# A change to a kernel

A Trainium2 kernel in raw Bass. Each change is traced through the code before it is run; then its result is given, and at the end why.

## The inputs

The reference program's inputs, by name, type and shape:

~~~text
x: float32 [50000, 64]
src: int32 [25000]
dst: int32 [25000]
edge_type_8: int32 [25000]
edge_weight: float32 [25000]
L0_gnn_W_msg: float32 [128, 64]
L0_gnn_b_msg: float32 [64]
L0_gnn_W_upd: float32 [128, 64]
L0_gnn_b_upd: float32 [64]
L1_gnn_W: float32 [64, 64]
L1_gnn_b: float32 [64]
L2_gnn_task_embedding: float32 [64]
L2_gnn_Wq: float32 [64, 64]
L2_gnn_bq: float32 [64]
L2_gnn_Wk: float32 [64, 64]
L2_gnn_bk: float32 [64]
L2_gnn_Wv: float32 [64, 64]
L2_gnn_bv: float32 [64]
L2_gnn_ek_tab: float32 [8, 64]
L2_gnn_ev_tab: float32 [8, 64]
L2_gnn_es_tab: float32 [8, 4]
L2_gnn_eg_tab: float32 [8, 4]
L2_gnn_Wo: float32 [64, 64]
L2_gnn_bo: float32 [64]
L2_gnn_ln1_g: float32 [64]
L2_gnn_ln1_b: float32 [64]
L2_gnn_W1: float32 [64, 128]
L2_gnn_b1: float32 [128]
L2_gnn_W2: float32 [128, 64]
L2_gnn_b2: float32 [64]
L2_gnn_ln2_g: float32 [64]
L2_gnn_ln2_b: float32 [64]
L2_gnn_Wf: float32 [64, 128]
L2_gnn_bf: float32 [128]
L3_gnn_t: float32 [1]
~~~

## The kernel

This version passes the check below. Parts that the changes do not touch are left out, as marked.

~~~python
import numpy as np
import concourse.bass as bass
from concourse import mybir
from contextlib import ExitStack
F32 = mybir.dt.float32
BF16 = mybir.dt.bfloat16
I32 = mybir.dt.int32
ALU = mybir.AluOpType
ACT = mybir.ActivationFunctionType
AX = mybir.AxisListType
P = 128
NODES, EDGES, C = 50000, 25000, 64
NH, HD, NET, FF = 4, 16, 8, 128
G = 28
J = 4
# ... lines 16 to 43 left out
    for _ in range(N_SUB):
# ... lines 45 to 56 left out
def allocate(nc, ctx, net):
    def sb(name, shape, dt=F32):
        return ctx.enter_context(nc.sbuf_tensor(name, shape, dt))
    net.ident = sb("ident", [P, P])
    net.identb = sb("identb", [P, P], BF16)
    net.negidentb = sb("negidentb", [P, P], BF16)
    net.ones = sb("ones", [1, P])
    net.eps = sb("eps", [P, 1])
    net.w_ends = sb("w_ends", [P, P])
    net.b_msg = sb("b_msg", [P, C])
    net.w_upd = sb("w_upd", [P, C])
    net.w_lin = sb("w_lin", [P, P])
    net.wq = sb("wq", [P, C])
    net.wk = sb("wk", [C, C])
    net.wv = sb("wv", [C, CV])
    net.bq = sb("bq", [P, 1])
    net.tabs = sb("tabs", [3 * NET, C + 2 * CV], BF16)
    net.tab_k, net.tab_v, net.tab_l = net.tabs[:, 0:C], net.tabs[:, C:C + CV], net.tabs[:, C + CV:C + 2 * CV]
    net.head_sum = sb("head_sum", [P, CV])
    net.w_out = sb("w_out", [P, P])
    net.w1 = sb("w1", [P, FF])
    net.b1 = sb("b1", [FF, 1])
    net.w2 = sb("w2", [FF, C])
    net.norms = sb("norms", [P, 4, C])
    net.bias_parts = sb("bias_parts", [3, 4, J, C], BF16)
    net.ones3 = sb("ones3", [3, P], BF16)
    net.dst_end = sb("dst_end", [P, TILES], I32)
def prepare(nc, net):
    d = net.dram
    with ExitStack() as ctx:
        ctx.callback(nc.all_engine_barrier)
        def sb(name, shape, dt=F32):
            return ctx.enter_context(nc.sbuf_tensor(name, shape, dt))
# ... lines 90 to 116 left out
        ps = ctx.enter_context(nc.psum_tensor("ps_gate", [P, 512], F32))
# ... lines 118 to 130 left out
        with nc.Block() as block:
            loads = [
# ... lines 133 to 136 left out
                (net.b_msg[:, :], d["L0_gnn_b_msg"][None, :].to_broadcast([P, C])),
# ... lines 138 to 143 left out
                (bk[:, :], d["L2_gnn_bk"][None, :].to_broadcast([NET, C])),
                (bv[:, :], d["L2_gnn_bv"][None, :].to_broadcast([NET, C])),
# ... lines 146 to 155 left out
                (net.norms[:, 0, :], d["L2_gnn_ln1_g"][None, :].to_broadcast([P, C])),
                (net.norms[:, 1, :], d["L2_gnn_ln1_b"][None, :].to_broadcast([P, C])),
                (net.norms[:, 2, :], d["L2_gnn_ln2_g"][None, :].to_broadcast([P, C])),
                (net.norms[:, 3, :], d["L2_gnn_ln2_b"][None, :].to_broadcast([P, C])),
# ... lines 160 to 172 left out
            def _(pe):
                pe.wait_ge(loaded, all_loaded)
                nc.tensor.matmul(ps[0:1, 0:2 * C], task[:, :], wf[:, :], start=True, stop=True).then_inc(film_done, 1)
# ... lines 176 to 185 left out
            def _(v):
# ... lines 187 to 191 left out
                v.wait_ge(loaded, all_loaded)
                nc.vector.tensor_copy(net.identb[:, :], net.ident[:, :])
                nc.vector.tensor_scalar(net.negidentb[:, :], net.ident[:, :], NEG, None, ALU.mult)
                nc.vector.memset(net.wv[:, C:CV], 0.0)
                nc.vector.memset(net.eps[:, :], EPS)
                nc.vector.memset(types[:, 2 * C:C + CV], 1.0)
                nc.vector.tensor_tensor(types[:, 0:C], ek[:, :], bk[:, :], ALU.add)
                nc.vector.tensor_tensor(types[:, C:2 * C], ev[:, :], bv[:, :], ALU.add)
                v.wait_ge(film_done, 1)
                nc.vector.tensor_tensor(gb[:, :], ps[0:1, 0:2 * C], bf_row[:, :], ALU.add).then_inc(gb_ready, 1)
                v.wait_ge(tanh_done, 1)
                nc.vector.tensor_scalar(gate[:, :], gate[:, :], 0.5, 1.0, ALU.mult, ALU.add).then_inc(gate_ready, 1)
                v.drain()
                nc.vector.tensor_tensor(gated[:, :], bo_row[:, :], gate[:, :], ALU.mult)
                v.drain()
                nc.vector.tensor_tensor(rows[:, 2, :], gated[:, :], gb[:, C:2 * C], ALU.add)
                nc.vector.tensor_tensor(rows[:, 3, :], rows[:, 3, :], a1_row[:, :], ALU.add)
                v.wait_ge(up_bias_done, 1)
                nc.vector.tensor_tensor(net.b1[:, :], net.b1[:, :], ps3[:, 0:1], ALU.add)
                nc.vector.tensor_scalar(net.w1[:, :], net.w1[:, :], g1[:, :], None, ALU.mult)
                v.wait_ge(spread_done, 1)
                for half in (slice(0, C), slice(C, P)):
                    nc.vector.tensor_tensor(net.w_out[half, half], wo[half, :], ps2[half, 0:C], ALU.mult)
                left = rows
                for i in range(3):
                    v.drain()
                    nc.vector.tensor_copy(parts[i][:, :, :], left[:, :, :])
                    v.drain()
                    nc.vector.tensor_copy(repeated[i][:, :, :, :], parts[i][:, :, :].unsqueeze(2).to_broadcast([1, 4, J, C]))
                    nc.vector.tensor_tensor(rest[:, :, :], left[:, :, :], parts[i][:, :, :], ALU.subtract)
                    left = rest
                v.wait_ge(log_done, 1)
                nc.vector.tensor_scalar(leg[:, :], leg[:, :], -10.0, 10.0, ALU.max, ALU.min)
                v.drain()
                nc.vector.tensor_tensor(es[:, :], es[:, :], leg[:, :], ALU.add)
                v.drain()
                nc.vector.tensor_copy(types[:, C + CV:2 * C + CV].rearrange("e (h d) -> e h d", d=HD),
                                      es[:, :].unsqueeze(2).to_broadcast([NET, NH, HD]))
                nc.vector.tensor_copy(types[:, 2 * C + CV:], es[:, :])
                left = types
                for i in range(3):
                    v.drain()
                    nc.vector.tensor_copy(type_parts[i][:, :], left[:, :])
                    v.drain()
                    nc.vector.tensor_tensor(type_rest[:, :], left[:, :], type_parts[i][:, :], ALU.subtract)
# ... lines 237 to 242 stand in the diff
    with ExitStack() as ctx:
        ctx.callback(nc.all_engine_barrier)
        def sb(name, shape, dt=F32):
            return ctx.enter_context(nc.sbuf_tensor("p_" + name, shape, dt))
        def ps(name, shape):
            return ctx.enter_context(nc.psum_tensor("p_" + name, shape, F32))
        def sem(name):
            return stage_semaphore(nc, ctx, "p_" + name)
        nodes = [sb(f"nodes{i}", [HALF, 2, P], I32) for i in range(2)]
        lanes = [sb(f"lanes{i}", [HALF, 2, P], I32) for i in range(2)]
        rows = [sb(f"rows{i}", [HALF, 2, P], I32) for i in range(2)]
        rows_f = [sb(f"rows_f{i}", [HALF, 2, P]) for i in range(2)]
        lane_f = sb("lane_f", [HALF, 2, P])
        lane_b = sb("lane_b", [HALF, 2, P], BF16)
        tile_f = sb("tile_f", [HALF, 2, P])
        weight = sb("weight", [HALF, 2, P])
        cols = [sb(f"cols{i}", [P, BLOCKS], I32) for i in range(2)]
        cols_f = [sb(f"cols_f{i}", [P, BLOCKS]) for i in range(3)]
        dst_f = sb("dst_f", [HALF, 2, P])
        previous = sb("previous", [HALF, 2, 2], I32)
        edge_tile = sb("edge_tile", [HALF, 2, 2], I32)
        finish_at = sb("finish_at", [HALF, 2, 2])
        numbers = sb("numbers", [P, ITEMS])
        blocks = sb("blocks", [HALF, 2])
        past = [sb(f"past{h}", [HALF, ITEMS]) for h in range(2)]
        inside = [sb(f"inside{h}", [HALF, ITEMS]) for h in range(2)]
        ones_f = sb("ones_f", [HALF, P])
        block_of = sb("block_of", [P, ITEMS])
        tile_of = sb("tile_of", [P, ITEMS])
        lane_of = sb("lane_of", [P, ITEMS])
        lots = sb("lots", [1, LOTS, PLAN], I32)
        first_of = sb("first_of", [1, LOTS + 1], I32)
        none = sb("none", [1, 4], I32)
        turned = [ps(f"turned{i}", [P, 2, 256]) for i in range(2)]
        turned_weight = ps("turned_weight", [P, 512])
        spread_block = ps("spread_block", [P, 2, 512])
        spread_dst = ps("spread_dst", [P, 2, 512])
        names = ("loaded", "rows_ready", "turned_done", "cols_ready", "past_ready", "spread_done", "items_ready", "stored")
        loaded, rows_ready, turned_done, cols_ready, past_ready, spread_done, items_ready, stored = map(sem, names)
        parts = (slice(0, 512), slice(512, ITEMS))
        with nc.Block() as block:
            @block.sync
            def _(sp):
                for tile, column in ((nodes[0], net.dram["src"]), (nodes[1], net.dram["dst_ext"][1:1 + EP])):
                    sp.dma_start(tile[:, :, :], column.rearrange("(h b e) -> b h e", h=2, e=P)).then_inc(loaded, 16)
# ... lines 288 to 293 left out
                sp.dma_start(net.dst_rows[0:1].unsqueeze(0), none[:, 0:1]).then_inc(stored, 16)
                sp.dma_start(net.dst_rows[1 + EP:4 + EP].unsqueeze(0), none[:, 0:3]).then_inc(stored, 16)
# ... lines 296 to 324 left out
            def _(v):
# ... lines 326 to 356 left out
                for n, part in enumerate(parts):
                    wide = part.stop - part.start
                    nc.vector.tensor_scalar(block_of[:, part], spread_block[:, n, 0:wide], float(BLOCKS - 1), None, ALU.min)
                v.drain()
                nc.vector.tensor_tensor(tile_of[:, :], numbers[:, :], block_of[:, :], ALU.subtract)
                v.drain()
                for n, part in enumerate(parts):
                    wide = part.stop - part.start
                    nc.vector.scalar_tensor_tensor(lane_of[:, part], tile_of[:, part], float(-P), spread_dst[:, n, 0:wide], ALU.mult, ALU.add)
                block_in, tile_in = (row[0:1, 0:LOTS * LOT].rearrange("o (g q) -> o g q", q=LOT) for row in (block_of, tile_of))
                nc.vector.tensor_copy(lots[:, :, 0:LOT], block_in)
                nc.vector.tensor_tensor(lots[:, :, LOT:2 * LOT], tile_in, tile_in[:, :, 0:1].to_broadcast([1, LOTS, LOT]), ALU.subtract)
                nc.vector.tensor_copy(first_of[:, :], tile_of[0:1, 0:ITEMS:LOT])
                v.drain()
                nc.vector.tensor_scalar(lots[:, :, CHUNK_AT + 1], lots[:, :, LOT - 1], 2, None, ALU.logical_shift_right)
                v.drain()
                nc.vector.tensor_scalar(lots[:, :, CHUNK_AT], lots[:, :, CHUNK_AT + 1], 1.0, None, ALU.add)
                v.drain()
                v.sem_inc(items_ready, 1)
                v.wait_ge(turned_done, 1)
                nc.vector.tensor_copy(cols_f[0][:, :], turned[0][:, 0, 0:BLOCKS])
                nc.vector.tensor_copy(cols_f[1][:, :], turned[0][:, 1, 0:BLOCKS])
                nc.vector.tensor_copy(cols_f[2][:, :], turned_weight[:, 0:BLOCKS])
                nc.vector.tensor_copy(cols[1][:, :], turned[1][:, 0, 0:BLOCKS])
                v.drain()
                nc.vector.scalar_tensor_tensor(cols[0][:, :], cols_f[0][:, :], float(TILES), cols_f[1][:, :], ALU.mult, ALU.add)
                v.drain()
                v.sem_inc(cols_ready, 1)
def first_norm(nc, net):
    with ExitStack() as ctx:
        ctx.callback(nc.all_engine_barrier)
        def sb(name, shape, dt=F32):
            return ctx.enter_context(nc.sbuf_tensor("n_" + name, shape, dt))
        def ps(name):
            return ctx.enter_context(nc.psum_tensor("n_" + name, [P, 512], F32))
        def sem(name):
            return stage_semaphore(nc, ctx, "n_" + name)
        X = [sb(f"x{s}", [P, G, C]) for s in range(2)]
        XC = [sb(f"xc{s}", [P, G, C]) for s in range(2)]
        SQ = [sb(f"sq{s}", [P, G, C]) for s in range(2)]
        H = [sb(f"h{s}", [P, G, C]) for s in range(2)]
        FS = [sb(f"fs{s}", [P, G, C]) for s in range(2)]
        FD = [sb(f"fd{s}", [P, G, C]) for s in range(2)]
        zt = [sb(f"zt{b}", [P, 2 * P]) for b in range(2)]
        mean = [sb(f"mean{s}", [P, G]) for s in range(2)]
# ... lines 402 to 407 stand in the diff
        names = ("centred", "squared", "var_ready", "rstd_ready", "normed", "turned", "zt_ready", "mm_done", "src_out", "dst_out", "pe_turn")
        centred, squared, var_ready, rstd_ready, normed, turned, zt_ready, mm_done, src_out, dst_out, pe_turn = map(sem, names)
        LAST = SUPER - 1
        def at(t, d):
            return 2 * t + d, d % 2, t + d // 2
        def end_rows(b, which):
            return po[b][:, :, 0:2 * P].rearrange("p h (r e c) -> p r h e c", r=2, e=2)[:, :, :, which, :]
        def four(tile, i):
            return tile[:, i * J:(i + 1) * J, :].rearrange("p (r h) c -> p r h c", h=2)
        with nc.Block() as block:
            @block.sync
            def _(sp):
                def load(c):
                    sp.dma_start(X[c[1]][:, :, :], rows_of(net.x_in, c[0], G)).then_inc(loaded[c[1]], 16)
                def store_h(c):
                    sp.wait_ge(normed, c[0] + 1)
                    sp.dma_start(rows_of(net.h0, c[0], G), H[c[1]][:, :, :]).then_inc(stored_h[c[1]], 16)
                def store_ends(c):
                    sp.wait_ge(src_out, SUBS * (c[0] + 1))
                    sp.dma_start(rows_of(net.from_src, c[0], G), FS[c[1]][:, :, :]).then_inc(stored_e[c[1]], 16)
                    sp.wait_ge(dst_out, SUBS * (c[0] + 1))
                    sp.dma_start(rows_of(net.from_dst, c[0], G), FD[c[1]][:, :, :]).then_inc(stored_e[c[1]], 16)
                def next_load(c, after):
                    sp.wait_ge(centred, c[0] + 1)
                    load(after)
                load(at(0, 0))
                load(at(0, 1))
                next_load(at(0, 0), at(0, 2))
                store_h(at(0, 0))
                with sp.Fori(0, SUPER // 2 - 2) as t:
                    for d in (1, 2):
                        next_load(at(t, d), at(t, d + 2))
                        store_ends(at(t, d - 1))
                        store_h(at(t, d))
                next_load(at(0, LAST - 2), at(0, LAST))
                for d in range(LAST - 2, LAST + 1):
                    store_ends(at(0, d - 1))
                    store_h(at(0, d))
                store_ends(at(0, LAST))
                for s in range(2):
                    sp.wait_ge(stored_h[s], 16 * (SUPER // 2))
                    sp.wait_ge(stored_e[s], 32 * (SUPER // 2))
            @block.vector
            def _(v):
                def spread(x):
                    return x.unsqueeze(2).to_broadcast([P, G, C])
# ... lines 454 to 475 left out
                def from_dst(c, subs):
                    r, s, h = c
                    for i in subs:
                        if i == 0:
                            v.wait_ge(stored_e[s], 32 * h)
                        v.wait_ge(src_out, SUBS * r + i + 1)
                        bias = net.b_msg[:, :].unsqueeze(1).unsqueeze(1).to_broadcast([P, 2, 2, C])
                        nc.vector.tensor_tensor(four(FD[s], i), end_rows((s + i) % 2, 1), bias, ALU.add).then_inc(dst_out, 1)
                def step(c, done):
                    for part, subs in ((total, (0,)), (centre, (1, 2)), (variance, (3, 4)), (scale, (5, 6))):
                        if c is not None:
                            part(c)
                        if done is not None:
                            from_dst(done, subs)
                step(at(0, 0), None)
                with v.Fori(0, SUPER // 2 - 1) as t:
                    for d in (1, 2):
                        step(at(t, d), at(t, d - 1))
                step(at(0, LAST), at(0, LAST - 1))
                step(None, at(0, LAST))
            @block.tensor
            def _(pe):
                def turn(c, i, start):
                    r, s, h = c
                    q, b = SUBS * r + i, (s + i) % 2
                    if not (start and i < 2):
                        pe.wait_ge(zt_ready, q - 1)
                    pe.sem_inc(pe_turn, 1)
                    for n in range(2):
                        first = i * J + 2 * n
                        last = nc.tensor.transpose(pt[b][:, n * P:(n + 1) * P],
                                                   H[s][:, first:first + 2, :].rearrange("p j c -> p (j c)"), net.ident[:, :])
                    last.then_inc(turned, 1)
                def step(c, start=False):
                    r, s, h = c
                    pe.wait_ge(normed, r + 1)
                    turn(c, 0, start)
                    for i in range(SUBS):
                        q, b = SUBS * r + i, (s + i) % 2
                        if i + 1 < SUBS:
                            turn(c, i + 1, start)
                        pe.wait_ge(zt_ready, q + 1)
                        if not (start and i < 2):
                            pe.wait_ge(dst_out, q - 1)
                        pe.sem_inc(pe_turn, 1)
                        for j in range(J):
                            half, pair = slice(j % 2 * C, (j % 2 + 1) * C), j // 2
# ... lines 523 to 528 stand in the diff
                    step(at(t, 2))
                step(at(0, LAST))
            @block.scalar
            def _(act):
                def square(c):
                    r, s, h = c
                    act.wait_ge(centred, r + 1)
                    nc.scalar.activation(SQ[s][:, :, :], XC[s][:, :, :], ACT.Square, scale=C ** -0.5).then_inc(squared, 1)
                def root(c):
                    r, s, h = c
                    act.wait_ge(var_ready, r + 1)
                    nc.scalar.activation(rstd[s][:, :], rstd[s][:, :], ACT.Sqrt, bias=net.eps[:, :]).then_inc(rstd_ready, 1)
                def turn_copy(c, i, start):
                    r, s, h = c
                    q, b = SUBS * r + i, (s + i) % 2
                    act.wait_ge(turned, q + 1)
                    if not (start and i < 2):
                        act.wait_ge(mm_done, q - 1)
                    nc.scalar.activation(zt[b][:, :], pt[b][:, 0:2 * P], ACT.Copy).then_inc(zt_ready, 1)
                def from_src(c, i):
                    r, s, h = c
                    q, b = SUBS * r + i, (s + i) % 2
                    if i == 0:
                        act.wait_ge(stored_e[s], 32 * h)
                    act.wait_ge(mm_done, q + 1)
                    nc.scalar.activation(four(FS[s], i), end_rows(b, 0), ACT.Copy).then_inc(src_out, 1)
                def step(c, done, start=False):
                    if done is not None:
                        turn_copy(done, 0, start)
                    for i in range(SUBS):
                        if done is not None:
                            if i + 1 < SUBS:
                                turn_copy(done, i + 1, start)
                            from_src(done, i)
                        if i == 1 and c is not None:
                            square(c)
                        elif i == 3 and c is not None:
                            root(c)
                step(at(0, 0), None)
                step(at(0, 1), at(0, 0), True)
                with act.Fori(0, SUPER // 2 - 1) as t:
                    for d in (2, 3):
                        step(at(t, d), at(t, d - 1))
                step(None, at(0, LAST))
def lot_items(nc, pe, plan, g):
    row = plan[0:1, g * PLAN:g * PLAN + 2 * LOT]
    _, at = nc.values_load_multi_w_load_instructions(row, engines=(nc.tensor.engine,), min_val=0, max_val=BLOCKS - 1,
                                                     skip_runtime_bounds_check_because="the plan is clamped where it is made")
    chunks = pe.value_load(plan[0:1, g * PLAN + CHUNK_AT:g * PLAN + CHUNK_AT + 1], min_val=1, max_val=CHUNKS)
    return at[0:LOT], [u.with_bounds(min_val=0, max_val=LOT - 1) for u in at[LOT:2 * LOT]], chunks
def edge_sums(nc, net, layer, sums):
# ... lines 580 to 582 left out
    with ExitStack() as ctx:
        ctx.callback(nc.all_engine_barrier)
        def sb(name, shape, dt=F32):
            return ctx.enter_context(nc.sbuf_tensor(n + name, shape, dt))
# ... lines 587 to 595 left out
        nothing = sb("nothing", [3, LOT * (C + 1)], BF16)
        ps = [ctx.enter_context(nc.psum_tensor(f"{n}ps{s}", [P, 512], F32)) for s in range(2)]
# ... lines 598 to 605 left out
        with nc.Block() as block:
# ... lines 607 to 654 left out
            def _(v):
# ... lines 656 to 663 left out
                def one_hots(g, s, start=False):
                    if not start:
                        v.wait_ge(multiplied, g - 1)
                    nc.vector.tensor_tensor(hot[s][:, :, :], lane[:, LOT * g:LOT * (g + 1)].unsqueeze(2).to_broadcast([P, LOT, P]),
                                            numbers[:, :].unsqueeze(1).to_broadcast([P, LOT, P]), ALU.is_equal).then_inc(hot_ready, 1)
                def place(g, s):
# ... lines 670 to 672 left out
                    nc.vector.tensor_tensor(here, ps[s][:, 0:LOT * wide].rearrange("p (u c) -> p u c", c=wide), here, ALU.add)
# ... lines 674 to 682 left out
            def _(pe):
# ... lines 684 to 686 left out
                for g in range(LOTS):
                    s = g % 2
                    pe.wait_ge(placed, g + 1)
                    nc.tensor.matmul(ps[s][:, 0:LOT * wide], net.ones3[:, :], nothing[:, 0:LOT * wide], start=True, stop=False)
# ... lines 691 to 693 left out
                    by_slot = ps[s][:, 0:LOT * wide].rearrange("p (u c) -> p u c", c=wide)
# ... lines 695 to 702 left out
def attention_sums(nc, net):
    with ExitStack() as ctx:
        ctx.callback(nc.all_engine_barrier)
        def sb(name, shape, dt=F32):
            return ctx.enter_context(nc.sbuf_tensor("a_" + name, shape, dt))
        def ps(name):
            return ctx.enter_context(nc.psum_tensor("a_" + name, [P, 512], F32))
# ... lines 710 to 733 left out
        pt, pg, pq, pk, pv, pl, pr = map(ps, (
# ... lines 735 to 746 left out
        with nc.Block() as block:
            @block.sync
            def _(sp):
                def load(c, s):
# ... lines 751 to 754 left out
                    sp.dma_start(etype[s][:, :], net.etype[bass.ds(c * CH, CH)].unsqueeze(0).to_broadcast([T3, CH])).then_inc(loaded[s], 16)
# ... lines 756 to 785 left out
            def _(pe):
                def turn(t, s):
# ... lines 788 to 791 left out
                    for j in range(J):
                        last = nc.tensor.transpose(pt[:, j:CH:J], ends[s][:, j, :], net.ident[:, :])
# ... lines 794 to 802 left out
                def project(t, s):
# ... lines 804 to 813 left out
                    for j in range(J):
                        last = nc.tensor.matmul(pg[0:CV, j:CH:J], fresh[s][:, j:j + 1].to_broadcast([P, CV]),
# ... lines 816 to 845 left out
            def _(act):
                def copies(t, s):
# ... lines 848 to 850 left out
                    nc.scalar.activation(feat[:, :], pt[:, :], ACT.Copy).then_inc(feat_ready, 1)
# ... lines 852 to 883 left out
            def _(v):
# ... lines 885 to 920 left out
                def divide(t, s):
# ... lines 922 to 929 left out
                    for j in range(J):
                        last = nc.vector.tensor_tensor(
                            out[s][:, j, :].rearrange("p (h d) -> p h d", d=HD),
                            sums_rows[:, j, 0:C].rearrange("p (h d) -> p h d", d=HD),
                            dsum[:, j, :].unsqueeze(2).to_broadcast([P, NH, HD]), ALU.mult)
# ... lines 935 to 938 left out
                types(0, 0, True)
                make_flags(0, 0)
                products(0, 0)
                types(0, 1, True)
                make_flags(0, 1)
                softmax(0, 0)
                sums(0, 0)
                products(0, 1)
                with v.Fori(0, LAST) as t:
                    for s in range(2):
                        types(t + 1, s)
                        make_flags(t + 1, s)
                        softmax(t + s, 1 - s)
                        sums(t + s, 1 - s)
                        products(t + 1, s)
                        divide(t, s)
                softmax(LAST, 1)
                sums(LAST, 1)
                divide(LAST, 0)
                divide(LAST, 1)
def node_update(nc, net, layer, sums=None):
    n = f"u{layer}_"
    TURNS = J if layer == 0 else J // 2
    aggw = C + 1 if layer == 0 else C
    hw = C + 1 if layer == 1 else C
    with ExitStack() as ctx:
        ctx.callback(nc.all_engine_barrier)
        def sb(name, shape, dt=F32):
            return ctx.enter_context(nc.sbuf_tensor(n + name, shape, dt))
        def ps(name):
            return ctx.enter_context(nc.psum_tensor(n + name, [P, 512], F32))
        def sem(name):
            return stage_semaphore(nc, ctx, n + name)
        X = [sb(f"x{s}", [P, G, C]) for s in range(2)]
        if layer:
            A = [sb(f"a{s}", [P, G, C]) for s in range(2)]
        Z = [sb(f"z{s}", [P, G, P if layer == 0 else hw]) for s in range(2)]
        if layer == 2:
            T = [sb(f"t{s}", [P, G, C]) for s in range(2)]
        H = [sb(f"h{s}", [P, G, C if layer == 1 else C + 1]) for s in range(2)]
        chains = 2 if layer == 2 else 1
        XC = [sb(f"xc{n}", [P, G, C]) for n in range(chains)]
        SQ = [sb(f"sq{n}", [P, G, C]) for n in range(chains)]
        mean = [sb(f"mean{n}", [P, G]) for n in range(chains)]
        rstd = [sb(f"rstd{n}", [P, G]) for n in range(chains)]
# ... lines 984 to 991 stand in the diff
        names = ("z_ready", "turned", "zt_ready", "mm_done", "evacuated", "inputs_used", "normed", "pe_turn")
        (z_ready, turned, zt_ready, mm_done, evacuated, inputs_used, normed, pe_turn) = map(sem, names)
        if layer == 0:
            inv_count = [sb(f"inv_count{s}", [P, G]) for s in range(2)]
            dinv = [sb(f"dinv{s}", [P, G]) for s in range(2)]
            deg_ready, dinv_ready = map(sem, ("deg_ready", "dinv_ready"))
            earlier_lane = sb("earlier_lane", [P, P])
            all_lanes = sb("all_lanes", [P, P])
            edges_of = sb("edges_of", [P, TILES])
            upto = sb("upto", [P, TILES])
            ones_t = sb("ones_t", [P, TILES])
            has_edge = sb("has_edge", [P, TILES])
            in_tile, of_tile = ps("in_tile"), ps("of_tile")
            lanes_loaded, edges_copied, edges_summed = map(sem, ("lanes_loaded", "edges_copied", "edges_summed"))
        if layer == 2:
            Y = [sb(f"y{s}", [P, G, C]) for s in range(2)]
            TG = [sb(f"tg{s}", [P, G, C]) for s in range(2)]
            node_end = sb("node_end", [P, SUPER, G])
            ends_loaded = sem("ends_loaded")
            u = [sb(f"u{b}", [FF, 2, CH // 2]) for b in range(2)]
            pf = [ctx.enter_context(nc.psum_tensor(f"{n}pf{b}", [P, 2, 512], F32)) for b in range(2)]
            loaded_x = [sem(f"loaded_x{s}") for s in range(2)]
            gathered = [[sem(f"gathered{s}_{i}") for i in range(SUBS)] for s in range(2)]
            up_done, gelu_done, t_ready, tg_ready, tail_ready = map(
                sem, ("up_done", "gelu_done", "t_ready", "tg_ready", "tail_ready"))
        weight = (net.w_upd, net.w_lin, net.w_out)[layer]
        x_in = (net.x_in, net.x1, net.x2)[layer]
        h_in = (net.h0, net.h1d, net.h2)[layer]
        x_out = (net.x1, net.x2, net.out)[layer]
        h_out = (net.h1d, net.h2, net.term0)[layer]
        LAST = SUPER - 1
        in_loads = 2 if layer < 2 else 1
        def summed(number, columns=slice(0, C)):
            return sums[:, bass.ds(G * number, G), columns]
        def at(t, d):
            return 2 * t + d, d % 2, t + d // 2
        def attend_phase(j):
            return (2 * j[0] - 1, 1)
        def mlp_phase(j):
            return (2 * j[0] + 2, 0)
        FIRST_PHASE, LAST_PHASE = (0, 0), (2 * LAST + 1, 1)
        with nc.Block() as block:
            @block.sync
            def _(sp):
                def load(c):
# ... lines 1037 to 1087 left out
                            sp.wait_ge(inputs_used, at(t, d + 2)[0] + 1)
                            load(at(t, d + 4))
                            swap_x(t, d)
                    for d in (LAST - 3, LAST - 2):
                        swap_x(0, d)
                    for d in (LAST - 1, LAST):
                        sp.wait_ge(tail_ready, d + 1)
                        store_h(at(0, d))
                        store_x(at(0, d), X)
                for s in range(2):
                    sp.wait_ge(stored_x[s], 16 * (SUPER // 2))
                    sp.wait_ge(stored_h[s], 16 * (SUPER // 2))
            @block.tensor
            def _(pe):
                def turn(source, phase, i, start):
                    q, b = phase[0] * SUBS + i, (phase[1] + i) % 2
                    if not start or i > 1:
                        pe.wait_ge(zt_ready, q - 1)
                    pe.sem_inc(pe_turn, 1)
                    per = J // TURNS
                    for n in range(TURNS):
                        first = i * J + n * per
                        last = nc.tensor.transpose(pt[b][:, n * P:(n + 1) * P],
                                                   source[:, first:first + per, :].rearrange("p j c -> p (j c)"), net.ident[:, :])
                    last.then_inc(turned, 1)
                def set_bias(b, which):
                    nc.tensor.matmul(po[b][:, 0:J * C], net.ones3[:, :],
                                     net.bias_parts[:, which, :, :].rearrange("k j c -> k (j c)"), start=True, stop=False)
                def products(source, phase, start=False, ready=None):
                    if ready is not None:
                        ready(0)
                    turn(source, phase, 0, start)
                    for i in range(SUBS):
                        q, b = phase[0] * SUBS + i, (phase[1] + i) % 2
                        if i + 1 < SUBS:
                            if ready is not None:
                                ready(i + 1)
                            turn(source, phase, i + 1, start)
                        pe.wait_ge(zt_ready, q + 1)
                        if not start or i > 1:
                            pe.wait_ge(evacuated, q - 1)
                        pe.sem_inc(pe_turn, 1)
                        width = J * C // TURNS
                        set_bias(b, layer)
                        for n in range(TURNS):
# ... lines 1133 to 1138 stand in the diff
                    def up(i):
                        b = (phase[1] + i) % 2
                        pe.wait_ge(zt_ready, phase[0] * SUBS + i + 1)
                        pe.sem_inc(pe_turn, 1)
                        for half in range(2):
# ... lines 1144 to 1149 stand in the diff
                        pe.wait_ge(evacuated, phase[0] * SUBS + i - 1)
                        pe.sem_inc(pe_turn, 1)
                        set_bias(b, 3)
                        for j in range(J):
                            half, pair = j % 2, j // 2
# ... lines 1155 to 1160 stand in the diff
                    for i in range(SUBS):
                        if i + 1 < SUBS:
                            up(i + 1)
                        if i + 2 < SUBS:
                            turn(T[s], phase, i + 2, False)
                        down(i)
                if layer == 0:
                    pe.wait_ge(lanes_loaded, 16)
# ... lines 1169 to 1174 stand in the diff
                        products((Z if layer == 0 else A)[c[1]], (c[0], c[1]), start)
                    step(at(0, 0), True)
                    with pe.Fori(0, SUPER // 2 - 1) as t:
                        step(at(t, 1))
                        step(at(t, 2))
                    step(at(0, LAST))
                else:
                    def attend(c, phase, start=False):
                        def ready(i):
                            pe.wait_ge(gathered[c[1]][i], 16 * J * (c[2] + 1))
                        products(A[c[1]], phase, start, ready)
                    attend(at(0, 0), FIRST_PHASE, True)
                    attend(at(0, 1), attend_phase(at(0, 1)))
                    mlp(at(0, 0), mlp_phase(at(0, 0)))
                    with pe.Fori(0, SUPER // 2 - 1) as t:
                        for d in (2, 3):
                            attend(at(t, d), attend_phase(at(t, d)))
                            mlp(at(t, d - 1), mlp_phase(at(t, d - 1)))
                    mlp(at(0, LAST), LAST_PHASE)
            @block.scalar
            def _(act):
                def copy(phase, i, start, after_up=False):
                    q, b = phase[0] * SUBS + i, (phase[1] + i) % 2
                    act.wait_ge(turned, q + 1)
                    if not after_up and (not start or i > 1):
                        act.wait_ge(mm_done, q - 1)
                    nc.scalar.activation(zt[b][:, :], pt[b][:, 0:TURNS * P], ACT.Copy).then_inc(zt_ready, 1)
                def gelu(c, phase, i):
                    q, b = phase[0] * SUBS + i, (phase[1] + i) % 2
                    act.wait_ge(up_done, c[0] * SUBS + i + 1)
                    act.wait_ge(mm_done, q - 1)
                    nc.scalar.activation(u[b][:, :, :], pf[b][:, :, 0:CH // 2], ACT.Gelu, bias=net.b1[:, :]).then_inc(gelu_done, 1)
                def square(r, n=0):
                    act.wait_ge(centred[n], r + 1)
                    nc.scalar.activation(SQ[n][:, :, :], XC[n][:, :, :], ACT.Square, scale=C ** -0.5).then_inc(squared[n], 1)
                def root(r, n=0):
                    act.wait_ge(var_ready[n], r + 1)
                    nc.scalar.activation(rstd[n][:, :], rstd[n][:, :], ACT.Sqrt, bias=net.eps[:, :]).then_inc(rstd_ready[n], 1)
                def degree_root(c):
                    act.wait_ge(deg_ready, c[0] + 1)
                    nc.scalar.activation(dinv[c[1]][:, :], dinv[c[1]][:, :], ACT.Sqrt).then_inc(dinv_ready, 1)
                if layer < 2:
                    def step(c, before=None, after=None):
                        for i in range(SUBS):
                            copy((c[0], c[1]), i, before is None)
# ... lines 1220 to 1276 left out
            def _(v):
                def spread(x):
                    return x.unsqueeze(2).to_broadcast([P, G, C])
                def channels(x):
                    return x.unsqueeze(1).to_broadcast([P, G, C])
# ... lines 1282 to 1454 left out
            def _(pool):
                if layer < 2:
                    with pool.Fori(0, SUPER // 2) as t:
                        for s in range(2):
                            pool.wait_ge(loaded[s], 16 * in_loads * (t + 1))
                            if layer == 0:
                                pool.wait_ge(deg_ready, 2 * t + s + 1)
                                nc.gpsimd.tensor_tensor(Z[s][:, :, C:P], summed(2 * t + s),
                                                        inv_count[s][:, :].unsqueeze(2).to_broadcast([P, G, C]), ALU.mult).then_inc(z_ready, 1)
                            else:
                                nc.gpsimd.tensor_tensor(A[s][:, :, :], summed(2 * t + s), Z[s][:, :, C:C + 1].to_broadcast([P, G, C]), ALU.mult)
                                pool.drain()
                                nc.gpsimd.tensor_tensor(A[s][:, :, :], A[s][:, :, :], Z[s][:, :, 0:C], ALU.add).then_inc(z_ready, 1)
                else:
                    def channels(which):
                        return net.norms[:, which, :].unsqueeze(1).to_broadcast([P, G, C])
# ... lines 1471 to 1493 left out
def sort_by_source(nc, net):
    with ExitStack() as ctx:
        ctx.callback(nc.all_engine_barrier)
        def sb(name, shape, dt=F32):
            return ctx.enter_context(nc.sbuf_tensor("s_" + name, shape, dt))
        def ps(name):
            return ctx.enter_context(nc.psum_tensor("s_" + name, [P, 512], F32))
# ... lines 1501 to 1507 left out
        earlier = sb("earlier", [P, SET * P])
# ... lines 1509 to 1542 left out
        histogram, smaller = ps("histogram"), ps("smaller")
        counts = [ps(f"counts{s}") for s in range(2)]
        starts_of = [ps(f"starts_of{q}") for q in range(SET)]
# ... lines 1546 to 1557 left out
        with nc.Block() as block:
            @block.sync
            def _(sp):
# ... lines 1561 to 1563 left out
                def load_rows(g):
                    part = slice(g * SET * P, (g + 1) * SET * P)
                    sp.dma_start(key_row[g % 2][:, :], net.src_key[part].unsqueeze(0).to_broadcast([P, SET * P])).then_inc(row_loaded[g % 2], 16)
                    sp.dma_start(lane_row[g % 2][:, :], net.src_lane[part].unsqueeze(0).to_broadcast([P, SET * P])).then_inc(row_loaded[g % 2], 16)
# ... lines 1568 to 1573 left out
                for later in net.lists:
                    sp.dma_start(later.src[0:1].unsqueeze(0), minus[:, :]).then_inc(filled, 16)
# ... lines 1576 to 1599 left out
            def _(v):
# ... lines 1601 to 1613 left out
                def one_hots(g):
                    to_lane, to_tile = hots_of(g)
                    nc.vector.tensor_tensor(to_lane, lane_of[:, SET * g:SET * (g + 1)].unsqueeze(2).to_broadcast([P, SET, P]),
                                            iota[:, 0:P].unsqueeze(1).to_broadcast([P, SET, P]), ALU.is_equal)
# ... lines 1618 to 1703 left out
            def _(pe):
# ... lines 1705 to 1715 left out
                for g in range(SETS):
# ... lines 1717 to 1719 left out
                    if g + 1 < SETS:
# ... lines 1721 to 1723 left out
                        nc.tensor.matmul(counts[1 - s][:, 0:TILES], net.identb[:, :], start_hi[s][:, :], start=True, stop=False)
                        nc.tensor.matmul(counts[1 - s][:, 0:TILES], net.identb[:, :], start_lo[s][:, :], start=False, stop=False)
# ... lines 1726 to 1745 left out
def diffuse(nc, net):
# ... lines 1747 to 1749 left out
    with ExitStack() as ctx:
        ctx.callback(nc.all_engine_barrier)
        def sb(name, shape, dt=F32):
            return ctx.enter_context(nc.sbuf_tensor("d_" + name, shape, dt))
        def ps(name):
            return ctx.enter_context(nc.psum_tensor("d_" + name, [P, 512], F32))
# ... lines 1756 to 1758 left out
        before = sb("before", [P, P], BF16)
# ... lines 1760 to 1816 left out
        pt, pk, pr, pc, pl = ps("pt"), ps("pk"), ps("pr"), ps("pc"), ps("pl")
# ... lines 1818 to 1893 left out
        def all_steps(engine, one_step, length, tail, join=nothing):
# ... lines 1895 to 1910 left out
        def steps(engine, name, begin, finish, tail, join=nothing, chunks=step_chunks):
# ... lines 1912 to 1925 left out
        with nc.Block() as block:
            @block.sync
            def _(sp):
                for dst, src in ((before_f, "c_before"), (ratios, "c_ratios"), (pos0, "c_pos0"), (row0, "c_row0"), (slots, "c_slots")):
                    sp.dma_start(dst[:, :], net.dram[src][:, :]).then_inc(loaded, 16)
                sp.dma_start(tcol[:, :], net.dram["L3_gnn_t"][None, :].to_broadcast([P, 1])).then_inc(loaded, 16)
# ... lines 1932 to 1950 left out
                def tail(n):
                    now = net.lists[1 - SPLIT % 2]
                    for i in range(2):
                        sp.dma_start(tail_rsrc[:, i:i + 1], now.src[1 + i:1 + i + P].unsqueeze(1)).then_inc(tail_loaded, 16)
                    sp.dma_start(tail_idx[:, :], now.idx[1:1 + P].unsqueeze(1)).then_inc(tail_loaded, 16)
                    sp.dma_start(tail_rw[:, :], now.w[1:1 + P].unsqueeze(1)).then_inc(tail_loaded, 16)
                def finish(parity, first, c, s, n):
# ... lines 1958 to 1964 left out
                    sp.dma_start(then.src[bass.ds(at + 1, CH)].unsqueeze(0), kept[s][SRC:SRC + 1, :]).then_inc(passed_on[s], 16)
                    sp.dma_start(then.idx[bass.ds(at + 1, CH)].unsqueeze(0), kept_i[s][IDX:IDX + 1, :]).then_inc(passed_on[s], 16)
                    sp.dma_start(then.w[bass.ds(at + 1, CH)].unsqueeze(0), kept[s][WEIGHT:WEIGHT + 1, :]).then_inc(passed_on[s], 16)
# ... lines 1968 to 2018 left out
            def _(pe):
                pe.wait_ge(set_up, 1)
                def finish(parity, first, c, s, n):
# ... lines 2022 to 2026 left out
                    for j in range(J):
                        nc.tensor.matmul(pk[0:W, j:CH:J], keep[:, j:j + 1].to_broadcast([P, W]), net.identb[:, :], start=True, stop=True)
                    for j in range(J):
                        last = nc.tensor.transpose(pt[0:W, j:CH:J], prod[:, j, :], net.ident[:, :])
# ... lines 2031 to 2043 left out
                def tail(n):
                    pe.wait_ge(diags_ready, 1)
                    nc.tensor.matmul(pt[:, 0:P], ones_f[:, :], tail_diag[0][:, :], start=True, stop=True)
# ... lines 2047 to 2053 left out
                    nc.tensor.matmul(pt[:, 0:C], same_src[:, :], total[:, :], start=True, stop=True).then_inc(summed, 1)
                steps(pe, "pe", nothing, finish, tail)
            @block.scalar
            def _(act):
                def finish(parity, first, c, s, n):
                    k = n.read(n.total)
                    act.wait_ge(spread, k + 1)
                    nc.scalar.activation(turned[:, :], pt[0:W, :], ACT.Copy).then_inc(moved, 1)
# ... lines 2062 to 2079 left out
            def _(v):
# ... lines 2081 to 2095 left out
                def finish(parity, first, c, s, n):
# ... lines 2097 to 2119 left out
                    nc.vector.tensor_tensor(prod[:, :, 0:C], near[s][:, :, 0:C], wl[:, :].unsqueeze(2).to_broadcast([P, J, C]),
# ... lines 2121 to 2167 left out
                def tail():
# ... lines 2169 to 2184 left out
                    nc.vector.tensor_scalar(tail_end_of[:, :], pt[:, 0:P], row0[:, 1:2], None, ALU.is_equal)
# ... lines 2186 to 2196 left out
                    nc.vector.tensor_copy(tail_out[:, :], pt[:, 0:C]).then_inc(tail_out_ready, 1)
# ... lines 2198 to 2234 left out
    net = Net()
    net.dram = dram
    net.x_in, net.etype, net.out = dram["x"], dram["etype"], out
    def table(name, rows, cols, dt=F32):
        return nc.dram_tensor(name, [rows, cols], dt, kind="Internal").ap()
    net.h0 = table("h0", NP, C)
    net.h1d = table("h1d", NP, C + 1)
    net.h2 = table("h2", NP, C)
    net.x1 = table("x1", NP, C)
    net.x2 = table("x2", NP, C)
    net.from_src = table("from_src", NP, C)
    net.from_dst = table("from_dst", NP, C)
    net.src_cols = table("src_cols", P, BLOCKS, I32)
    net.dst_cols = table("dst_cols", P, BLOCKS, I32)
    net.item_lane = table("item_lane", P, ITEMS)
    net.lot_plan = table("lot_plan", 1, LOTS * PLAN, I32)
    net.lot_first = table("lot_first", 1, LOTS + 1, I32)
    net.src_rows = nc.dram_tensor("src_rows", [EP], I32, kind="Internal").ap()
    net.dst_rows = nc.dram_tensor("dst_rows", [EP + 4], I32, kind="Internal").ap()
    net.flows = table("flows", NP, C)
    net.attended = table("attended", 1 + EP, C)
    net.term0 = table("term0", NP, C + 1)
    net.terms = [table(f"terms{p}", EP + 2 * CH, C + 1) for p in range(2)]
    net.lane_cols = table("lane_cols", P, BLOCKS)
    net.tile_cols = table("tile_cols", P, BLOCKS)
    net.weight_cols = table("weight_cols", P, BLOCKS)
    net.src_key = nc.dram_tensor("src_key", [EP], F32, kind="Internal").ap()
    net.src_lane = nc.dram_tensor("src_lane", [EP], BF16, kind="Internal").ap()
    net.node_end = nc.dram_tensor("node_end", [NP], F32, kind="Internal").ap()
    net.lists0 = table("list0", LIST_ROWS, 4, I32)
    def column(name, dt=F32):
        return nc.dram_tensor(name, [LIST_ROWS], dt, kind="Internal").ap()
    net.lists = []
# ... lines 2268 to 2277 left out
        for layer in range(2):
# ... lines 2279 to 2295 left out
~~~

## The check

Each version is built for the chip and then run in the instruction-level simulator with its race detector on. The run must end, and the outputs must be finite and agree with the reference within bounds. A version can fail by a data race, a semaphore race, a deadlock, NaN or inf, wrong values, a read of memory that it has not written, or a refusal by the build. The simulator fills memory that was never written with NaN and refuses most reads of bytes that still belong to an earlier tile.

## Change 1, to the kernel above

~~~diff
--- before.py
+++ after.py
@@ -237,6 +237,10 @@
                     left = type_rest
                 v.drain()
                 v.sem_inc(parts_ready, 1)
+def fill(nc, net, bank, count):
+    for _ in range(count):
+        nc.tensor.matmul(bank[:, :].rearrange("p (r c) -> p r c", c=P), net.identb[:, :],
+                         net.identb[:, :].unsqueeze(1).to_broadcast([P, J, P]), start=True, stop=True)
 def rows_of(table, chunk, rows):
     return table[0:NP, :].rearrange("(p n) c -> p n c", p=P)[:, bass.ds(chunk * rows, rows), :]
 def plan_items(nc, net):
@@ -402,6 +406,7 @@
         rstd = [sb(f"rstd{s}", [P, G]) for s in range(2)]
         pt = [ps(f"pt{b}") for b in range(2)]
         po = [ctx.enter_context(nc.psum_tensor(f"n_po{b}", [P, 2, 512], F32)) for b in range(2)]
+        unread = ps("unread")
         loaded = [sem(f"loaded{s}") for s in range(2)]
         stored_h = [sem(f"stored_h{s}") for s in range(2)]
         stored_e = [sem(f"stored_e{s}") for s in range(2)]
@@ -523,6 +528,8 @@
                             last = nc.tensor.matmul(po[b][:, j % 2, pair * P:(pair + 1) * P], zt[b][half, pair * P:(pair + 1) * P], net.w_ends[half, :],
                                                     start=True, stop=True)
                         last.then_inc(mm_done, 1)
+                        fill(nc, net, unread, 2)
+                fill(nc, net, unread, 24)
                 step(at(0, 0), True)
                 with pe.Fori(0, SUPER // 2 - 1) as t:
                     step(at(t, 1))
@@ -984,8 +991,13 @@
         centred, squared, var_ready, rstd_ready = (
             [sem(f"{x}{n}") for n in range(chains)] for x in ("centred", "squared", "var_ready", "rstd_ready"))
         zt = [sb(f"zt{b}", [P, TURNS * P]) for b in range(2)]
-        pt = [ps(f"pt{b}") for b in range(2)]
+        if layer == 2:
+            both = ps("pt")
+            pt = [both[:, b * 2 * P:(b + 1) * 2 * P] for b in range(2)]
+        else:
+            pt = [ps(f"pt{b}") for b in range(2)]
         po = [ps(f"po{b}") for b in range(2)]
+        unread = ps("unread")
         loaded = [sem(f"loaded{s}") for s in range(2)]
         stored_x = [sem(f"stored_x{s}") for s in range(2)]
         stored_h = [sem(f"stored_h{s}") for s in range(2)]
@@ -1133,6 +1145,7 @@
                             last = nc.tensor.matmul(po[b][:, n * width:(n + 1) * width], zt[b][:, n * P:(n + 1) * P], weight[:, :],
                                                     start=False, stop=n == TURNS - 1)
                         last.then_inc(mm_done, 1)
+                        fill(nc, net, unread, (2, 3, 4)[layer])
                 def mlp(c, phase):
                     number, s, _ = c
                     pe.wait_ge(t_ready, number + 1)
@@ -1144,6 +1157,7 @@
                             lanes = slice(half * C, (half + 1) * C)
                             last = nc.tensor.matmul(pf[b][:, half, 0:CH // 2], net.w1[lanes, :], zt[b][lanes, :], start=True, stop=True)
                         last.then_inc(up_done, 1)
+                        fill(nc, net, unread, 2)
                     def down(i):
                         b = (phase[1] + i) % 2
                         pe.wait_ge(gelu_done, number * SUBS + i + 1)
@@ -1155,6 +1169,7 @@
                             last = nc.tensor.matmul(po[b][:, j * C:(j + 1) * C], u[b][:, half, pair * P:(pair + 1) * P], net.w2[:, :],
                                                     start=False, stop=j == J - 1)
                         last.then_inc(mm_done, 1)
+                        fill(nc, net, unread, 2)
                     turn(T[s], phase, 0, False)
                     turn(T[s], phase, 1, False)
                     up(0)
@@ -1169,6 +1184,7 @@
                     pe.wait_ge(edges_copied, 1)
                     nc.tensor.matmul(in_tile[:, 0:TILES], earlier_lane[:, :], edges_of[:, :], start=True, stop=True)
                     nc.tensor.matmul(of_tile[:, 0:TILES], all_lanes[:, :], edges_of[:, :], start=True, stop=True).then_inc(edges_summed, 1)
+                fill(nc, net, unread, 24)
                 if layer < 2:
                     def step(c, start=False):
                         pe.wait_ge(z_ready, c[0] + 1)
~~~

### Trace

1. Hunks in order.
   - Hunk 1 adds `fill`: `count` matmuls with `net.identb` as both operands, each writing a whole [P, 512] fp32 bank.
   - Hunk 2 adds `unread` in `first_norm`.
   - Hunk 3 puts `fill(..., 2)` after each sub's matmuls and `fill(..., 24)` before the first step there.
   - Hunk 4, in `node_update`, replaces the two `pt` tensors by two 256-column views of one tensor `both` when `layer == 2`, and adds `unread`.
   - Hunks 5 to 8 add fills after the matmuls of `products`, after `up`, after `down`, and before the first step. No semaphore or wait changes.

2. Operands of `fill`. The stationary operand is `identb`, [128, 128] bf16 in SBUF. The moving operand is `identb` viewed as [P, J, P] with step 0 on the middle dim: 4 × 128 = 512 columns. The output is [P, 4, 128] fp32, which is 2048 bytes, exactly one bank. Both operands have one dtype and start at partition 0. Legal for TensorE.

3. Who writes `identb`? `nc.vector.tensor_copy(net.identb[:, :], net.ident[:, :])` in `prepare`. Later the same queue runs `v.drain()` and `v.sem_inc(parts_ready, 1)`, and the stage ends with `ctx.callback(nc.all_engine_barrier)`. `first_norm` and `node_update` are separate stages that use the network after that preparation, so the bytes are there under that name. The product is an identity and finite, and nothing in the printed lines reads `unread`.

4. Banks in `first_norm`. `pt` takes 2, `po` as [P, 2, 512] twice takes 4, `unread` takes 1: 7 of 8. It fits.

5. Banks in `node_update`.
   - Layer 0: `pt` 2, `po` 2, `unread` 1, `in_tile` and `of_tile` 2: 7.
   - Layer 1: 2 + 2 + 1 = 5.
   - Layer 2: `both` 1, `po` 2, `unread` 1, `pf` 2 × 2 = 4: 8. With two `pt` banks it would be 9, which explains hunk 4. All fit on the printed allocations.

6. Do fills disturb accumulation groups? A start clears written-bits over the whole bank it writes. `unread` owns its bank, so the open group in `po[b]` (`set_bias` start, then `start=False`) is untouched. The fill also stands after `last.then_inc(mm_done, 1)`, so the increment stays on the real last matmul. Repeated writes of `unread` all come from TensorE, whose matmuls complete in program order per the Trainium skill's TensorE page. `first_norm`, layer 0 and layer 1 keep separate `pt` banks, so their cross-engine pairs are as before.

7. Row tiles near fills. In `up` the two halves use `net.w1[lanes, :]` at partitions 0 and 64 and write `pf[b][:, 0]` and `pf[b][:, 1]`, separate banks. The following fill writes another bank again. No two row tiles share a bank there.

8. Shapes of the layer-2 views. `TURNS = J // 2 = 2`, so `turn` writes `pt[b][:, n * P:(n + 1) * P]` for n = 0, 1, columns 0 to 255, and `copy` reads `pt[b][:, 0:TURNS * P]`, 256 columns. The views are 256 wide: `both` columns 0 to 255 for b = 0, 256 to 511 for b = 1. No bytes overlap. In bytes, each is 1024 of the one 2048-byte bank.

9. Transposes and written-bits in the shared bank. A transpose of slot 1 may clear the bits of slot 0, but no matmul accumulates in `both`. Data stay. The values are not harmed this way.

10. Does anything order the PE write of one half against the ScalarE read of the other? Trip at the start of layer 2: `attend(at(0, 0), FIRST_PHASE, True)`, phase (0, 0). `ready(0)`, then `turn(..., 0, True)`: q = 0, b = 0, no `zt_ready` wait, two transposes, `turned` becomes 1. Loop i = 0: `ready(1)` waits `gathered[0][1]`, then `turn(..., 1, True)`: q = 1, b = 1, again no wait (`not start or i > 1` is false), two transposes into columns 256 to 511. Only then `pe.wait_ge(zt_ready, 1)`.
    Meanwhile ScalarE in `copy(phase, 0, True)` waits `turned >= 1` and reads columns 0 to 255 with `nc.scalar.activation(zt[b][:, :], pt[b][:, 0:TURNS * P], ACT.Copy)`. That read and the transposes of turn 1 have no wait between them in either direction.

11. Does the gather wait order them? `gathered[0][1]` is incremented by DMA transfers, not by ScalarE's copy. It can only shift the time of turn 1; it does not make it follow copy 0.

12. Middle trip, i = 2 to 3 in the first phase: `turn(3)` has q = 3, b = 1, and waits `zt_ready >= 2`, so copies 0 and 1 are done. Copy 2 reads b = 0 as soon as `turned >= 3`, which turn 2 has posted just before. So turn 3 writes `both` while copy 2 may read it. The rule `zt_ready >= q - 1` was made for two buffers in two banks: it protects the same half, not the same bank.

13. The MLP phase: `turn(T[s], phase, 0, False)` then `turn(T[s], phase, 1, False)` run back to back. The second waits `zt_ready >= q - 1` with its own q, which copy q - 1 (of turn 0) is not part of. ScalarE starts that copy at once on `turned`. The same pair again, once per MLP chunk, in the loop and in the last `mlp(at(0, LAST), LAST_PHASE)`.

14. Could `pe_turn` close it? PE only increments it (`pe.sem_inc(pe_turn, 1)`) in the printed lines, and the printed `copy` on ScalarE waits `turned` and `mm_done`. An increment by PE before its writes cannot hold PE until the copy ends. Some ScalarE and VectorE lines are left out, but the PE side of `turn` is printed whole, and its only wait there is `zt_ready >= q - 1`. ScalarE's copy of q - 1 could only be safe if it waited for turn q itself, and `copy` has no such wait: `turned >= q + 1` for its own q.

15. Is same-bank, different-column access a fault? The Trainium skill's PSUM page states that a TensorE write and a ScalarE read in one bank and quadrant at the same time collide even on disjoint columns, and that guarding goes by bank and quadrant, not by address. Both accesses cover all 128 partitions, so all four quadrants coincide. The code elsewhere agrees in style: `from_dst` waits `src_out` so that VectorE and ScalarE do not read one `po` bank together.

16. Weighing. Space, operands, initialisation and accumulation of the fills close. Hunk 4 leaves PE writes to `both` unordered with ScalarE reads of the same bank, first met at turn 1 against copy 0 in layer 2, and repeated on nearly every turn. No wait forms a new cycle, so deadlock is unlikely, and column bytes are disjoint, so wrong values would follow only from the collision. The forecast is a PSUM bank conflict reported as a data race.

Verdict before the run: it fails with a data race (chance of passing: 7 in 100).

### Result

The version failed with a data race.

~~~text
PsumBankConflict: PSUM bank conflict (core 0): Activation READ(u2_pt) and the earlier PE WRITE(u2_pt) both use PSUM bank 0, partitions 0-31, and nothing orders them: the earlier instruction is PE instruction #5989 and engine Activation is only synchronized with PE instructions through #5988.
Prior Instruction I-38009 :  PE Matmult out=[dt.float32@u2_pt_set+256:[[512, 128], [1, 128]]] in=[dt.float32@ident_set:[[128, 128], [1, 128]], dt.float32@u2_a0_set+256:[[1792, 128], [1, 128]]] start_tensor_calc=True stop_tensor_calc=True is_transpose=True tile_size=(128, 128) tile_position=(0, 0) 
Current Instruction I-39123 : ACT Activation wait:S[u2_turned]>=1 out=[dt.float32@u2_zt0_set:[[256, 128], [1, 256]]] in=[dt.float32@u2_pt_set:[[512, 128], [1, 256]], 0, 1, 0] func=ActivationFunctionType.Copy  update:S[u2_zt_ready]++1
~~~

## Trying a fix

Step 10 found it: PE #5989, writing `u2_pt_set+256`, belongs to turn 1; the Activation read behind `u2_turned>=1` is copy 0, synchronized only through #5988. With eight banks full, the halves must share, so every layer-2 turn q needs `zt_ready >= q`, inside `turn`.

~~~diff
--- before.py
+++ after.py
@@ -1114,6 +1114,6 @@
                 def turn(source, phase, i, start):
                     q, b = phase[0] * SUBS + i, (phase[1] + i) % 2
-                    if not start or i > 1:
-                        pe.wait_ge(zt_ready, q - 1)
+                    if not start or i > (0 if layer == 2 else 1):
+                        pe.wait_ge(zt_ready, q if layer == 2 else q - 1)
                     pe.sem_inc(pe_turn, 1)
                     per = J // TURNS
~~~

Turn q now follows copy q - 1, and copy q already follows turn q through `turned`, so the shared bank has one user at a time. The new risk is deadlock. In `products` and `mlp`, however, PE already needed that copy soon after the turn, and the copy waits for its own earlier turn only, or for matmuls already issued. Layers 0 and 1 and the bank total stay unchanged. The left-out ScalarE order and a hidden later conflict remain possible. Chance of passing: 90 in 100.

The patched version passed the check.

The run confirms that layer 2 builds and passes with the new wait; it was not run on a chip. The patch cures the fault and keeps the fills. It gives up the overlap of turn q with copy q - 1, in the attend phases and at turn 1 of `mlp`. "The halves must share" is too strong: that holds only while `unread` keeps its own bank. That every layer-2 turn needs the wait "inside `turn`" is too wide: the first turn of each later phase, and the turns after turn 1 in `mlp`, already followed copy q - 1, and there the wait adds no order.

## Why change 1 failed

The deciding rule, on the Trainium skill's PSUM page, is that ordering goes by bank and quadrant, not by address. Before the change the two buffers were separate banks, and `zt_ready >= q - 1` protected reuse of each. That page measured a TensorE write against a ScalarE read at disjoint columns raising an error and spoiling reads, so a chip is harmed when the two overlap in time.

The trace in hindsight. Step 10 decided it, and step 15 supplied the bank rule. Two claims are false. Step 16 says "repeated on nearly every turn". In `mlp`, `up(i + 1)` waits on `zt_ready` for the copy of turn i + 1 before `turn(T[s], phase, i + 2, False)`, so only turn 1 of each MLP phase is unordered against a copy, as step 13 counted; in each attend phase every turn but the first is. That is about half of the turns. Step 14 says that the copy of q - 1 "could only be safe if it waited for turn q itself". After turn 1 of each MLP phase it is safe without such a wait, because `up(i + 1)` holds PE until that copy is done. The patch orders the open pairs in the same direction, by holding turn q, and leaves `copy` unchanged.

The recounts hold: layer 2 takes 1 + 2 + 1 + 4 = 8 banks, 9 with two `pt`; turn 3 waits `zt_ready >= 2`; the views are 1024 bytes each. Step 11's claim that DMA increments `gathered` rests on left-out lines; the message settles that nothing orders the pair. The later pairs of steps 12 and 13 are not in the message; they follow from the printed lines of `turn`, `copy`, `products` and `mlp`. The result settles that disjoint columns do not excuse the overlap.

To carry over. When double buffers of PSUM are packed into one bank to save space, check that the waits order every access by one engine to one half against every access by another engine to the other half in the same quadrant, because waits made for reuse of the same buffer need not cover the shared bank.
